# A change to a kernel

A Trainium2 kernel in raw Bass. Each change is traced through the code before it is run; then its result is given, and at the end why.

## The inputs

From the reference program:

~~~python
kernel_name = 'mk_vit_tower_d2_tok_img512_r4_e273f9'
~~~

The reference program's inputs, by name, type and shape:

~~~text
x: float32 [128, 2, 104, 104]
L0_tok_gamma: float32 [10, 104, 104]
L0_tok_beta: float32 [10, 104, 104]
L0_tok_W: float32 [128, 10, 8, 8]
L0_tok_b: float32 [128]
L0_attn_positions: float32 [256, 128]
L0_attn_scales: float32 [256]
L0_attn_values: float32 [256, 128]
L0_attn_W_out: float32 [128, 128]
L0_attn_b_out: float32 [128]
L0_ffn_weight: float32 [128, 128]
L1_ffn_router_w: float32 [64, 128]
L1_ffn_bias: float32 [64]
L1_ffn_shared_w_gate: float32 [2, 64, 128]
L1_ffn_shared_w_up: float32 [2, 64, 128]
L1_ffn_shared_w_down: float32 [2, 128, 64]
L1_ffn_w_gate: float32 [64, 64, 128]
L1_ffn_w_up: float32 [64, 64, 128]
L1_ffn_w_down: float32 [64, 128, 64]
~~~

## The kernel

This version passes the check below. Parts that the changes do not touch are left out, as marked.

~~~python
from contextlib import ExitStack
import concourse.bass as bass
from concourse import mybir
ALU = mybir.AluOpType
ACT = mybir.ActivationFunctionType
AX = mybir.AxisListType
F32 = mybir.dt.float32
BF16 = mybir.dt.bfloat16
I32 = mybir.dt.int32
U32 = mybir.dt.uint32
RMAX = bass.bass_isa.ReduceOp.max
B, CH, S, PATCH, HP = 128, 2, 104, 8, 4
NI = S // PATCH
T = NI * NI
D = 128
NCTX = 5
K = CH * PATCH * PATCH
N = B * T
TG = 4
GA = -(-T // TG)
NN = 256
LN_EPS, TOK_EPS = 1e-5, 1e-7
FP8_MAX = 448.0
NPIX = float(2 * NCTX * S * S)
NPAD = NPIX - 2.0 * (S * S + 4 * (S - HP) ** 2)
ROUND = 1.5 * 2.0 ** 20
MINEXP = 2.0 ** -6
TINY = 1e-30
SCALE = 1.0 / 512.0 ** 0.5
NE, F, TOPK = 64, 64, 6
CAP = int(N * TOPK * 2.0 / NE)
CR = -(-CAP // 128) * 128 + 128
ZR = NE * CR
XI = D
XG = XI + 8
XD = XG + TOPK
# ... lines 37 to 42 stand in the diff
EARLY = TG * GSTEPS[0][1]
M0 = (TOPK * EARLY - NE + 1) // TG * TG
NT = -(-(TOPK * T + NE - 1) // TG) * TG
Q0, NQ = M0 // TG, NT // TG
QS = -(-(TOPK * EARLY + NE) // TG)
SUMS = QS + 10
KEPT = 7
def after(eng, sem, value):
    if not isinstance(value, int) or value > 0:
        eng.wait_ge(sem, value)
def stretch(eng, begin, end, lo, hi, period, do):
    a, b = max(begin, lo), min(end, hi)
    a, b = a + -a % period, b - b % period
    if b - a < 2 * period:
        a = b = end
    for s in range(begin, a):
        do(s // period, s % period)
    if b > a:
        with eng.Fori(a // period, b // period) as i:
            for u in range(period):
                do(i, u)
    for s in range(b, end):
        do(s // period, s % period)
def do_parts(parts, first, stop, slots, period, i, u):
    for lag, fn in parts:
        g = period * i + (u - lag)
        if not isinstance(g, int) or first <= g < stop:
            fn(g, (u - lag) % slots, (period // slots) * i + (u - lag) // slots)
def pipeline(eng, first, stop, parts, slots=2, begin=None, end=None):
    longest = max(lag for lag, _ in parts)
    begin = first if begin is None else begin
# ... lines 74 to 85 left out
            if not isinstance(s, int) or start <= s < start + EVERY * sums_stop:
                do_parts(sums, 0, GSTEPS[0][1], 2, period // EVERY, i, c)
        do_parts(parts, 0, stop, slots, period, i, u)
    stretch(eng, begin, end, start + EVERY * (max(lag for lag, _ in sums) + 2),
            min(stop - 1, start + EVERY * min(sums_stop, GSTEPS[0][1])), period, do)
def place_of(r, late):
    return late + 3 * (r // 2) + 2 * (r % 2)
def braid(eng, begin, end, late, parts, r_first, r_stop):
    nb, period = B // 2, 6
    def do(i, u):
        third, m = (u - late) % 3, (u - late) // 3
        c = 2 * m + (third == 2)
        for kind, lag, fn in parts:
            if kind == 'b':
                g = period * i + (u - lag)
                if not isinstance(g, int) or 0 <= g < nb:
                    fn(g, (u - lag) % 2, 3 * i + (u - lag) // 2)
            elif third != 1:
                g = 4 * i + (c - lag)
                if not isinstance(g, int) or r_first <= g < r_stop:
                    fn(g, (c - lag) % 4, i + (c - lag) // 4)
    longest = max([lag for kind, lag, fn in parts if kind == 'r'])
    stretch(eng, begin, end, place_of(max(r_first + longest, 4 + longest), late), min(nb, place_of(r_stop, late)),
            period, do)
def halves(fn):
    return lambda g, slot, rnd: fn(g, slot % 2, 2 * rnd + slot // 2)
def tiles_of(g, total=T):
    return min(TG, total - TG * g) if isinstance(g, int) else TG
def build(nc, io):
    def dram(name, shape):
        return nc.dram_tensor(name, shape, F32, kind="Internal").ap()
# ... lines 117 to 125 stand in the diff
            return c.enter_context(nc.sbuf_tensor(name, shape, dt))
        def sem(name):
            return ctx.enter_context(nc.semaphore(name))
        bank = [ctx.enter_context(nc.psum_tensor(f"bank{i}", [128, 512], F32)) for i in range(4)]
        wide = [ctx.enter_context(nc.psum_tensor(f"wide{i}", [128, 1024], F32)) for i in range(2)]
        ident = sb("ident", [128, 128])
        identb = sb("identb", [128, 128], BF16)
        ones = sb("ones", [128, 128])
        onesb = sb("onesb", [128, 128], BF16)
        before = sb("before", [128, 128])
        beforeb = sb("beforeb", [128, 128], BF16)
        eps_ln = sb("eps_ln", [128, 1])
        tenth = sb("tenth", [128, 1])
        wq = sb("wq", [128, 128], BF16)
        fscale = sb("fscale", [128, 4])
        mur = sb("mur", [128, B, 2, 2])
        front(nc, io, sb, bank, wide, dict(
            ident=ident, identb=identb, ones=ones, onesb=onesb, before=before, beforeb=beforeb,
            eps_ln=eps_ln, tenth=tenth, wq=wq, fscale=fscale, mur=mur), h1d, gbd, ytk)
        back(nc, io, sb, sem, bank, wide, dict(
            ident=ident, identb=identb, ones=ones, onesb=onesb, before=before, beforeb=beforeb,
            wq=wq, fscale=fscale, mur=mur, eps_ln=eps_ln), h1d, h3d, h4d, xed, ytk, out)
def front(nc, io, sb0, bank, wide, c, h1d, gbd, ytk):
    used = []
    def sem(name):
        used.append(nc.alloc_semaphore(name=name))
        return used[-1]
    with ExitStack() as ctx:
        def sb(name, shape, dt=F32):
            return sb0(name, shape, dt, ctx)
        ident, ones, onesb = c["ident"], c["ones"], c["onesb"]
# ... lines 157 to 180 left out
        mstdT = sb("mstdT", [18, 128], BF16)
        eps_tok = sb("eps_tok", [128, 1])
        tiny = sb("tiny", [128, 1])
        gbs = sb("gbs", [128, 2, 2, D])
        gparts = sb("gparts", [128, 2, 6, D], BF16)
        xs = sb("xs", [128, 2, TG, NCTX, 128])
        weff = sb("weff", [128, 2, TG, NCTX, 128])
        gbx = sb("gbx", [18, 2, TG * D], BF16)
        bst = sb("bst", [128, TG, 6])
        mv = sb("mv", [128, 2, TG, 2])
        std = sb("std", [128, 2, TG])
        rs0 = sb("rs0", [128, 2, TG])
        vr = sb("vr", [128, TG])
        xsq = sb("xsq", [128, 2, TG])
        xh = sb("xh", [128, 2, TG, D])
        xT = sb("xT", [128, TG, D])
        big = sb("big", [128, 6 * TG * NN])
        d2, lnr, rr = (big[:, i * TG * NN:(i + 1) * TG * NN].rearrange("p (j n) -> p j n", j=TG) for i in range(3))
        lg = big[:, 3 * TG * NN:5 * TG * NN].rearrange("p (s j n) -> p s j n", s=2, j=TG)
        mn = sb("mn", [128, 2, TG])
        zz = sb("zz", [128, 2, TG])
        rz = sb("rz", [128, TG])
        eT = big[:, 5 * TG * NN:6 * TG * NN].rearrange("p (j d) -> p j d", d=128)
        bst1 = sb("bst1", [128, TG, 6])
        mvs = sb("mvs", [128, TG, 2])
        mv1 = sb("mv1", [128, T, 2])
        hmax = sb("hmax", [128, T])
        hmin = sb("hmin", [128, T])
        hstd = sb("hstd", [128, T])
        am = sb("am", [128, 8])
        am2 = sb("am2", [128, 2])
# ... lines 212 to 218 stand in the diff
        s_w = sem("s_w")
        s_first = sem("s_first")
        s_gpart = sem("s_gpart")
        s_pq = sem("s_pq")
        s_const = sem("s_const")
        s_fix = sem("s_fix")
        s_vc = sem("s_vc")
        s_sq = sem("s_sq")
        s_sh = sem("s_sh")
        s_var = sem("s_var")
        s_mstd = sem("s_mstd")
        s_mT = sem("s_mT")
        s_gb = sem("s_gb")
        s_gbs = sem("s_gbs")
        s_gbo = sem("s_gbo")
        s_psq = sem("s_psq")
        s_psp = sem("s_psp")
        s_ps3 = sem("s_ps3")
        s_v2 = sem("s_v2")
        def begin_sp(sp):
            w = CH * S * S // 4
            def image(i):
                sp.dma_start(H[:, i * w:(i + 1) * w], io["ximg"][:, i * w:(i + 1) * w]).then_inc(s_img[i], 16)
            image(0)
            for dst, src in ((w5, "w5"), (gam, "gam"), (bet, "bet")):
                sp.dma_start(dst[:, :, :], io[src]).then_inc(s_first, 16)
            sp.dma_start(tokb[:, :], io["tokb"]).then_inc(s_first, 16)
            for i in range(1, 4):
                image(i)
            for dst, src in ((post, "post"), (valt, "valt"), (wot, "wot"), (bout, "bout"), (wffn, "wffn")):
                sp.dma_start(dst[:, :], io[src]).then_inc(s_w, 16)
# ... lines 250 to 261 left out
        def constants(g):
# ... lines 263 to 274 left out
            g.affine_select(out=ident[:, :], in_=ident[:, :], compare_op=ALU.not_equal, fill=1.0, base=0,
                            pattern=[[-1, 128]], channel_multiplier=1).then_inc(s_fix, 1)
            g.affine_select(out=c["before"][:, :], in_=c["before"][:, :], compare_op=ALU.is_ge, fill=1.0,
                            base=0, pattern=[[-1, 128]], channel_multiplier=1).then_inc(s_fix, 1)
# ... lines 279 to 301 left out
        def weigh(v, link, base, dst):
            link(v.tensor_reduce(part[:, 30:31], part[:, base:base + 4], AX.X, ALU.add))
            link(v.tensor_reduce(part[:, 31:32], part[:, base + 4:base + 8], AX.X, ALU.add))
            link(v.tensor_reduce(part[:, 32:33], part[:, base + 8:base + 12], AX.X, ALU.add))
# ... lines 306 to 309 left out
            def link(ins):
                count[0] += 1
                ins.then_inc(s_vc, 1)
                v.wait_ge(s_vc, count[0])
# ... lines 314 to 444 left out
        with nc.Block() as block:
            @block.sync
            def _(sp):
                begin_sp(sp)
                def load_x(g, slot, rnd):
                    nj = tiles_of(g)
                    after(sp, conv_done, g - 1)
                    sp.dma_start(xs[:, slot, 0:nj, :, :], io["xcol"][:, bass.ds(TG * g, nj), :, :])\
                        .then_inc(xs_in[slot], 16)
                def load_gb(g, slot, rnd):
                    nj = tiles_of(g)
                    sp.dma_start(gbx[:, slot, 0:nj * D], gbd[:, bass.ds(TG * D * g, nj * D)])\
                        .then_inc(gb_in[slot], 16)
                def clear(g, slot, rnd):
                    nj = tiles_of(g)
                    sp.dma_start(ytz[:, bass.ds(TG * TOPK * D * g, nj * TOPK * D)].rearrange("p (j n) -> p j n", n=384),
                                 zeros[:, :].unsqueeze(1).to_broadcast([128, 2 * nj, 384])).then_inc(yt_zero, 16)
                def store(g, slot, rnd):
                    nj = tiles_of(g)
                    sp.wait_ge(h1_ready, g + 1)
                    sp.dma_start(h1d[:, bass.ds(TG * g, nj), :], tok[:, bass.ds(TG * g, nj), :])\
# ... lines 466 to 478 left out
            def _(p):
                constants(p)
                p.wait_ge(s_first, 64)
                def fold(g, slot, rnd):
                    nj = tiles_of(g)
                    after(p, conv_done, g - 1)
                    for j in range(nj):
                        for k0, k1 in ((0, 3), (3, NCTX)):
                            ins = p.tensor_tensor(
                                weff[:, slot, j, k0:k1, :], w5[:, k0:k1, :],
                                gam[:, bass.ds(TG * g + j, 1), k0:k1].rearrange("p o c -> p (o c)").unsqueeze(2)
# ... lines 490 to 572 left out
            def _(a):
                def copy_h0(g, slot, rnd):
                    a.wait_ge(conv_done, g + 1)
                    nj = tiles_of(g)
                    a.activation(tok[:, bass.ds(TG * g, nj), :], psY[slot][:, 0:nj * D].rearrange("p (j d) -> p j d", d=D),
# ... lines 578 to 634 left out
            def _(v):
# ... lines 636 to 644 left out
                def stats0(g, slot, rnd):
                    v.wait_ge(h0_ready, g + 1)
                    stats(lambda j: tok[:, bass.ds(TG * g + j, 1), :].rearrange("p o d -> p (o d)"), bst,
                          lambda j: mv[:, slot, j, :], tiles_of(g), bn0, mv0, g)
                def normalise0(g, slot, rnd):
# ... lines 650 to 652 left out
                    for j in range(nj):
                        last = v.tensor_scalar(xh[:, slot, j, :], tok[:, bass.ds(TG * g + j, 1), :].rearrange("p o d -> p (o d)"),
                                               mv[:, slot, j, 0:1], rs0[:, slot, j:j + 1], ALU.subtract, ALU.mult)
                    last.then_inc(xh_ready, 1)
                    v.scalar_tensor_tensor(vr[:, 0:nj], mv[:, slot, 0:nj, 1], float(D), rs0[:, slot, 0:nj],
# ... lines 658 to 674 left out
                def residual(g, slot, rnd):
# ... lines 676 to 680 left out
                    for j in range(nj):
                        t = tok[:, bass.ds(TG * g + j, 1), :].rearrange("p o d -> p (o d)")
                        last = v.scalar_tensor_tensor(t, psO[:, j * D:(j + 1) * D], rz[:, j:j + 1], t, ALU.mult, ALU.add)
                    last.then_inc(h1_ready, 1)
                def stats1(g, slot, rnd):
                    nj = tiles_of(g)
                    v.wait_ge(h1_ready, g + 1)
                    here = tok[:, bass.ds(TG * g, nj), :]
                    v.tensor_reduce(hmax[:, bass.ds(TG * g, nj)], here, AX.X, ALU.max)
                    v.tensor_reduce(hmin[:, bass.ds(TG * g, nj)], here, AX.X, ALU.min)
                    stats(lambda j: tok[:, bass.ds(TG * g + j, 1), :].rearrange("p o d -> p (o d)"), bst1,
                          lambda j: mvs[:, j, :], nj, bn1, mvs_ready, g)
                    v.wait_ge(mvs_ready, g + 1)
                    v.tensor_reduce(mv1[:, bass.ds(TG * g, nj), :], mvs[:, 0:nj, :].unsqueeze(3), AX.X, ALU.max)\
# ... lines 695 to 700 left out
                def link(ins):
                    count[0] += 1
                    ins.then_inc(s_vf, 1)
                    v.wait_ge(s_vf, count[0])
# ... lines 705 to 737 left out
def quantise(v, link, src, scale, tmp, mag, dst):
    link(v.tensor_scalar(tmp, src, scale, FP8_MAX, ALU.mult, ALU.min))
    link(v.tensor_scalar(mag.bitcast(I32), tmp.bitcast(I32), 0x7F800000, None, ALU.bitwise_and))
# ... lines 741 to 743 left out
def back(nc, io, sb0, sem, bank, wide, c, h1d, h3d, h4d, xed, ytk, out):
    ident, identb, ones, onesb = c["ident"], c["identb"], c["ones"], c["onesb"]
    before, beforeb, wq, fscale, mur = c["before"], c["beforeb"], c["wq"], c["fscale"], c["mur"]
    NB = B // 2
    GR = GA
    ES = 4
    EI = 8
    C1 = GSTEPS[0][1]
    early = ExitStack()
    def sb(name, shape, dt=F32):
        return sb0(name, shape, dt)
    def sb_early(name, shape, dt=F32):
        return sb0(name, shape, dt, early)
    def entries(engine, table, first, count, top):
        return nc.values_load_multi_w_load_instructions(
            table[0:1, bass.ds(first, count)], engines=[engine], min_val=0, max_val=top,
            skip_runtime_bounds_check_because="the chip computes the table and keeps it within the bounds")[1]
    wgu = sb("wgu", [128, NE, 2 * F])
    wdt = sb("wdt", [F, NE, D])
    rwt = sb("rwt", [128, NE])
    rbias = sb("rbias", [128, NE])
    sgu = sb("sgu", [128, 4 * F])
    sdt = sb("sdt", [128, D])
    zrow = sb("zrow", [128, XW])
    h3s = sb("h3s", [128, 4, TG, D])
    xr = sb("xr", [128, 4, TG, XW])
    xri = xr[:, :, :, :].bitcast(U32)
    mask = sb("mask", [128, TG, NE], BF16)
    taken = sb("taken", [128, NE])
    taken1 = sb("taken1", [128, NE])
    first1 = sb("first1", [128, NE])
    h4 = sb("h4", [128, 2, TG, D])
    eiota = sb("eiota", [NE + 1, 2], I32)
    iiota = sb("iiota", [NE + 1, M0], I32)
    it = sb("it", [NE + 1, M0])
    itin = sb("itin", [NE + 1, M0])
    oh = sb("oh", [NE + 1, M0])
    col = sb("col", [NE + 1, 32])
    coli = sb("coli", [NE, 2], I32)
    firsti = sb("firsti", [128, NE], I32)
    tin = sb("tin", [1, NT], I32)
    texp = sb("texp", [1, NT], I32)
    ttail = sb("ttail", [1, NE], I32)
    texpb = sb("texpb", [128, NT])
    jki = sb("jki", [128, TG * TOPK], I32)
# ... lines 789 to 794 stand in the diff
    mrs = sb_early("mrs", [128, 2, 8])
    sdb = sb_early("sdb", [128, 4])
    rb = sb_early("rb", [128, 4])
    xq = sb_early("xq", [128, 4, D])
    qmag = sb_early("qmag", [128, 4, D])
    xqb = sb_early("xqb", [128, 4, D], BF16)
    xqT = sb_early("xqT", [128, 4, D], BF16)
    h2 = sb_early("h2", [128, 2, 4, D])
    bstc = sb_early("bstc", [128, 4, 6])
    mvc = sb_early("mvc", [128, 4, 2])
    xn = sb_early("xn", [128, 2, 4, D])
    zsum = sb_early("zsum", [128, 2, 4])
    xnT = sb_early("xnT", [128, 2, T + 1])
    e0 = sb_early("e0", [128, 2, T + 1])
    e1 = sb_early("e1", [128, 2, T + 1])
    rzb = sb_early("rzb", [128, 4])
    h3 = sb_early("h3", [128, 2, 4, D])
    bstd = sb_early("bstd", [128, TG, 6])
    mvd = sb_early("mvd", [128, TG, 2])
    rc = sb_early("rc", [128, TG])
    sdc = sb_early("sdc", [128, TG])
    x4T = sb_early("x4T", [128, TG, D])
    lo = sb_early("lo", [128, TG, NE + 2])
    lr = sb_early("lr", [128, TG, NE + 2])
    t8 = sb_early("t8", [128, TG, 8])
    top1 = sb_early("top1", [128, 2, TG])
    slotm = sb_early("slotm", [128, TG, NE])
    valid = sb_early("valid", [128, TG, NE])
    dest = sb_early("dest", [128, TG, NE])
    dk = sb_early("dk", [128, TG, 8])
    zk = sb_early("zk", [128, TG, TOPK])
    ex = sb_early("ex", [128, TG, NE])
    zz = sb_early("zz4", [128, TG])
    d6 = sb_early("d6", [128, TG, TOPK])
    e6 = sb_early("e6", [128, TG, TOPK])
# ... lines 830 to 836 left out
    xin = sb("xin", [128, ES, TG, XW])
    xini = xin[:, :, :, :].bitcast(U32)
    xeT = sb("xeT", [128, 2, TG, 128])
    the = sb("the", [128, 2, TG, F])
# ... lines 841 to 843 left out
    yo = sb("yo", [128, ES, TG, D])
    match = sb("match", [128, TG, TOPK])
    found = sb("found", [128, TG, 2, TOPK])
    gi = sb("gi", [128, EI, TG, 2])
    idxy = sb("idxy", [128, EI, TG], I32)
    yg = sb("yg", [128, 2, TG, TOPK, D])
# ... lines 850 to 852 left out
    for name in ("s_wt", "s_ws", "s_zr", "s_c", "upto_r", "s_c2", "s_h1",
# ... lines 854 to 860 left out
                 "xet_done", "xeT_r", "geu_done", "the_r", "ae_r", "hh_r", "ht_done", "hT_r", "dn_done", "match_r", "found_r", "gi_r", "idxy_r", "yo_r",
# ... lines 862 to 866 left out
    h4_out = [sem(f"h4_out{i}") for i in range(2)]
    scat = [sem(f"scat{i}") for i in range(4)]
    xin_in = [sem(f"xin_in{i}") for i in range(ES)]
    yo_out = [sem(f"yo_out{i}") for i in range(ES)]
    yg_in = [sem(f"yg_in{i}") for i in range(2)]
    h4_in = [sem(f"h4_in{i}") for i in range(2)]
    ot_out = [sem(f"ot_out{i}") for i in range(2)]
    pQT = bank[0][:, 0:256].bitcast(BF16)
    pF = bank[1]
    pX = (bank[0][:, 256:256 + T], bank[2][:, 2 * T:3 * T])
    pS0, pS1 = bank[2], bank[3]
    pP, rA = wide[0][:, 0:512], wide[0][:, 512:1024]
    rB, rC = wide[1][:, 0:512], wide[1][:, 512:1024]
    LATE = 5
    FILLED = 3
    WHOLE = (0, place_of(GA, LATE) + 1, LATE)
    CUT = place_of(GSTEPS[0][1], LATE) + 1
    eT_ = (bank[0], bank[2])
    eG = (bank[1], bank[3])
    eH = (wide[0][:, 0:512], wide[0][:, 512:1024])
    eO = (wide[1][:, 0:512], wide[1][:, 512:1024])
    SP, PE = mybir.EngineType.SP, mybir.EngineType.PE
    with nc.Block() as block:
        @block.gpsimd
        def _(p):
            p.memset(h1s[:, :, :, :], 0.0).then_inc(n["s_h1"], 1)
            p.memset(zrow[:, :], 0.0).then_inc(n["s_c"], 1)
            p.tensor_tensor(uptob[:, :], beforeb[:, :], identb[:, :], ALU.add).then_inc(n["upto_r"], 1)
            p.iota(jki[:, :], [[1, TG * TOPK]], base=-int(OUTSIDE), channel_multiplier=0)
            p.memset(lo[:, :, :], BIG)
            p.memset(taken[:, :], 0.0)
# ... lines 898 to 903 stand in the diff
                nj = tiles_of(g)
                p.wait_ge(n["row_r"], g + 1)
                p.wait_ge(n["goal_r"], g + 1)
                p.wait_ge(n["idx_r"], g + 1)
                p.nop(nofuse=True)
                for j in range(nj):
# ... lines 910 to 916 stand in the diff
                p.nop(nofuse=True)
# ... lines 918 to 924 stand in the diff
        @block.sync
        def _(sp):
            def load_h1(g, slot, rnd):
                after(sp, n["h2_r"], g - 1)
                src = h1d[bass.ds(2 * g, 2), :, :].rearrange("b t d -> t b d")
                sp.dma_start(h1s[:, slot, 0:4:2, :], src[0:HALF[0]]).then_inc(h1_in[slot], 16)
                sp.dma_start(h1s[0:HALF[1], slot, 1:4:2, :], src[HALF[0]:T]).then_inc(h1_in[slot], 16)
            def store_h3(g, slot, rnd):
                sp.wait_ge(n["h3_r"], g + 1)
                dst = h3d[bass.ds(2 * T * g, 2 * T), :].rearrange("(b t) d -> t b d", t=T)
                sp.dma_start(dst[0:HALF[0]], h3[:, slot, 0:4:2, :]).then_inc(h3_out[slot], 16)
                sp.dma_start(dst[HALF[0]:T], h3[0:HALF[1], slot, 1:4:2, :]).then_inc(h3_out[slot], 16)
            sp.wait_ge(n["s_h1"], 1)
            def load_h3(g, slot, rnd):
                nj = tiles_of(g)
                last = 3 * (slot // 2) + 2 + slot % 2
                for p in range(2):
                    stored = 3 * rnd + (last - p) // 2 + 1
                    sp.wait_ge(h3_out[p], 32 * (min(stored, NB // 2) if isinstance(stored, int) else stored))
                after(sp, n["h4_r"], g - 3)
                sp.dma_start(h3s[:, slot, 0:nj, :],
                             h3d[bass.ds(TG * 128 * g, nj * 128), :].rearrange("(p j) d -> p j d", p=128))\
                    .then_inc(h3_in[slot], 16)
            def store_h4(g, slot, rnd):
                nj = tiles_of(g)
                sp.wait_ge(n["h4_r"], g + 1)
                sp.dma_start(h4d[bass.ds(TG * 128 * g, nj * 128), :].rearrange("(p j) d -> p j d", p=128),
                             h4[:, slot, 0:nj, :]).then_inc(h4_out[slot], 16)
            def load_weights(g, slot, rnd):
                sp.dma_start(wgu[:, bass.ds(g, 1), :], io["wgu"][:, bass.ds(g, 1), :]).then_inc(n["s_wt"], 16)
                sp.dma_start(wdt[:, bass.ds(g, 1), :], io["wdt"][:, bass.ds(g, 1), :]).then_inc(n["s_wt"], 16)
            load_h1(0, 0, 0)
            load_h1(1, 1, 0)
            for dst, src in ((rwt, io["rwt"]), (sgu, io["sgu"]), (sdt, io["sdt"])):
                sp.dma_start(dst[:, :], src).then_inc(n["s_ws"], 16)
            sp.dma_start(rbias[:, :], io["rbias"].rearrange("o e -> (o e)").partition_broadcast(128)).then_inc(n["s_ws"], 16)
            sp.wait_ge(n["s_c"], 1)
            sp.dma_start(xed[ZR:ZR + 128, :], zrow[:, :]).then_inc(n["s_zr"], 16)
            braid(sp, 2, place_of(GR + 2, LATE) + 1, LATE,
                  [('b', 0, load_h1), ('b', 2, load_weights), ('b', 3, store_h3), ('r', 3, halves(store_h4)), ('r', 0, load_h3)], 0, GR)
            def load_rows(q, slot, rnd):
                rows = entries(SP, tin, TG * q, TG, ZR)
                after(sp, n["xet_done"], q - ES + 1)
                after(sp, n["found_r"], q - ES + 1)
                for j, row in enumerate(rows):
                    sp.dma_start(xin[:, slot, j, :], xed[bass.ds(row, 128), :]).then_inc(xin_in[slot], 16)
            def load_y(g, slot, rnd, kept=False):
# ... lines 972 to 978 stand in the diff
                sp.dma_start(h4s[:, slot, 0:nj, :],
                             h4d[bass.ds(TG * 128 * g, nj * 128), :].rearrange("(p j) d -> p j d", p=128))\
                    .then_inc(h4_in[slot], 16)
            def store_out(g, slot, rnd):
                nj = tiles_of(g)
                sp.wait_ge(n["ot_r"], g + 1)
                sp.dma_start(out[bass.ds(TG * 128 * g, nj * 128), :].rearrange("(p j) d -> p j d", p=128),
                             ot[:, slot, 0:nj, :]).then_inc(ot_out[slot], 16)
            def scattered_up_to(groups):
                for k in range(4):
                    sp.wait_ge(scat[k], 16 * TOPK * sum(tiles_of(g) for g in range(k, groups, 4)))
            def spread_up_to(stop):
                for k in range(ES):
                    sp.wait_ge(yo_out[k], 16 * TG * len(range(k, stop, ES)))
            sp.wait_ge(n["tab_ready"], 2)
            sp.wait_ge(n["s_zr"], 16)
            scattered_up_to(C1)
            rows = [(0, load_rows)]
            pipeline(sp, 0, NQ, rows, ES, end=2 * ES)
            def zero_tail(q, slot, rnd):
                row, = entries(SP, ttail, q - 2 * ES, 1, ZR - 128)
                sp.dma_start(xed[bass.ds(row, 128), :], zrow[:, :]).then_inc(n["tail_z"], 16)
            pipeline(sp, 0, NQ, rows + [(0, zero_tail)], ES, begin=2 * ES, end=2 * ES + NE)
            pipeline(sp, 0, NQ, rows, ES, begin=2 * ES + NE, end=Q0)
            sp.wait_ge(n["tail_z"], 16 * NE)
            scattered_up_to(GR)
            pipeline(sp, 0, NQ, rows, ES, begin=Q0, end=SUMS)
            spread_up_to(QS)
            sp.wait_ge(h4_out[0], 16 * (-(-GR // 2)))
            sp.wait_ge(h4_out[1], 16 * (GR // 2))
            move_sums = [(0, load_y), (2, store_out)]
            weave(sp, SUMS, NQ, NQ, rows, ES, SUMS, move_sums, NS)
# ... lines 1011 to 1022 left out
        def _(pe):
# ... lines 1024 to 1061 left out
            def turn_r(g, slot, rnd):
                pe.wait_ge(n["x4_r"], g + 1)
                after(pe, n["h4_r"], g)
                for j in range(tiles_of(g)):
                    last = pe.transpose(rA[:, j * 128:(j + 1) * 128], xr[:, slot, j, 0:D], ident[:, :])
# ... lines 1067 to 1109 left out
            def up(q, slot, rnd):
# ... lines 1111 to 1114 left out
                for j, e in enumerate(experts):
                    last = pe.matmul(eG[slot % 2][:, j * 128:(j + 1) * 128], xeT[:, slot % 2, j, :],
                                     wgu[:, bass.ds(e, 1), :].rearrange("p o f -> p (o f)"), start=True, stop=True)
# ... lines 1118 to 1125 left out
            def down(q, slot, rnd):
# ... lines 1127 to 1130 left out
                for j, e in enumerate(experts):
                    last = pe.matmul(eO[slot % 2][:, j * D:(j + 1) * D], hT[:, slot % 2, j, :],
                                     wdt[:, bass.ds(e, 1), :].rearrange("p o f -> p (o f)"), start=True, stop=True)
# ... lines 1134 to 1169 left out
            pipeline(pe, 0, NQ, [(0, turn_e), (1, up), (3, down), (2, turn_hh)], ES)
        @block.scalar
        def _(a):
# ... lines 1173 to 1192 left out
            def norm_q(g, slot, rnd):
                a.wait_ge(h1_in[slot], 32 * (rnd + 1))
                a.activation(mrs[:, slot, :], mur[:, bass.ds(2 * g, 2), :, :].rearrange("p i h m -> p (i h m)"), ACT.Copy)\
# ... lines 1196 to 1243 left out
            def copy_y(q, slot, rnd):
                a.wait_ge(n["dn_done"], q + 1)
                a.wait_ge(n["gi_r"], q + 1)
                if not isinstance(q, int) or q >= ES:
                    a.wait_ge(yo_out[slot % ES], 16 * TG * (2 * rnd + slot // ES))
                for j in range(TG):
                    last = a.activation(yo[:, slot % ES, j, :], eO[slot % 2][:, j * D:(j + 1) * D], ACT.Copy,
                                        scale=gi[:, slot, j, 0:1])
# ... lines 1252 to 1256 left out
        def _(v):
# ... lines 1258 to 1271 left out
            def quant(g, slot, rnd):
# ... lines 1273 to 1275 left out
                v.tensor_scalar(qmag[:, :, :].bitcast(I32), xq[:, :, :].bitcast(I32), 0x7F800000, None,
# ... lines 1277 to 1321 left out
            def norm(g, slot, rnd):
                nj = tiles_of(g)
                scattered(g, slot, rnd)
                for j in range(nj):
                    last = v.tensor_scalar(xr[:, slot, j, 0:D], h3s[:, slot, j, :], mvd[:, j, 0:1], rc[:, j:j + 1],
                                           ALU.subtract, ALU.mult)
                last.then_inc(n["x4_r"], 1)
            def scattered(g, slot, rnd):
                if not isinstance(g, int) or g >= 4:
                    v.wait_ge(scat[slot], 16 * TOPK * TG * rnd)
            def choose(g, slot, rnd):
# ... lines 1333 to 1349 left out
                v.tensor_tensor(d6[:, 0:nj, :], t8[:, 0:nj, 2:8],
                                top1[:, slot % 2, 0:nj].unsqueeze(2).to_broadcast([128, nj, TOPK]), ALU.add).then_inc(n["d6_r"], 1)
                v.wait_ge(n["rep_r"], g + 1)
                v.tensor_scalar(mask[:, 0:nj, :], lr[:, 0:nj, 0:NE], -BIG / 2, None, ALU.is_le).then_inc(n["mask_r"], 1)
            def silu_gate(g, slot, rnd):
                nj = tiles_of(g)
                v.wait_ge(n["th_r"], g + 1)
                after(v, n["hs_r"], g)
                v.scalar_tensor_tensor(sa[:, 0:nj, :], th[:, 0:nj, :], 1.0,
                                       rC[:, 0:nj * 128].rearrange("p (j f) -> p j f", j=nj), ALU.add, ALU.mult)\
                    .then_inc(n["sa_r"], 1)
            def silu_up(g, slot, rnd):
                nj = tiles_of(g)
                v.wait_ge(n["up_done"], g + 1)
                after(v, n["sh_done"], g)
                v.tensor_tensor(hs[:, 0:nj, :], sa[:, 0:nj, :], rC[:, 0:nj * 128].rearrange("p (j f) -> p j f", j=nj),
                                ALU.mult).then_inc(n["hs_r"], 1)
            def place(g, slot, rnd):
                nj = tiles_of(g)
                v.wait_ge(n["cum_done"], g + 1)
                after(v, n["taken_r"], g)
                v.tensor_tensor(slotm[:, 0:nj, :], rB[:, 256:256 + nj * NE].rearrange("p (j e) -> p j e", j=nj),
                                taken[:, :].unsqueeze(1).to_broadcast([128, nj, NE]), ALU.add).then_inc(n["slot_r"], 1)
                v.wait_ge(n["slot_r"], g + 1)
                v.tensor_tensor(taken[:, :], taken[:, :], rB[:, 0:NE], ALU.add).then_inc(n["taken_r"], 1)
                v.scalar_tensor_tensor(valid[:, 0:nj, :], slotm[:, 0:nj, :], float(CAP), mask[:, 0:nj, :],
                                       ALU.is_lt, ALU.mult).then_inc(n["valid_r"], 1)
                v.tensor_tensor(dest[:, 0:nj, :], slotm[:, 0:nj, :],
                                first1[:, :].unsqueeze(1).to_broadcast([128, nj, NE]), ALU.add).then_inc(n["dest0_r"], 1)
                v.wait_ge(n["dest0_r"], g + 1)
                v.wait_ge(n["valid_r"], g + 1)
                v.tensor_tensor(dest[:, 0:nj, :], dest[:, 0:nj, :], valid[:, 0:nj, :], ALU.mult).then_inc(n["dest_r"], 1)
                v.wait_ge(n["dest_r"], g + 1)
                v.nop(nofuse=True)
                for j in range(nj):
# ... lines 1385 to 1391 stand in the diff
                                       ALU.add, ALU.add).then_inc(n["idx_r"], 1)
            def denominator(g, slot, rnd):
                nj = tiles_of(g)
                v.wait_ge(n["ex_r"], g + 1)
                v.nop(nofuse=True)
                for j in range(nj):
                    last = v.max_index(xri[:, slot, j, XI:XI + 8], t8[:, j, :], lo[:, j, :])
                last.then_inc(n["which_r"], 1)
                v.wait_ge(n["e6_r"], g + 1)
                v.tensor_reduce(s6[:, 0:nj], e6[:, 0:nj, :], AX.X, ALU.add).then_inc(n["s6_r"], 1)
                v.wait_ge(n["s6_r"], g + 1)
                v.scalar_tensor_tensor(den[:, 0:nj], zz[:, 0:nj], 1e-9, s6[:, 0:nj], ALU.mult, ALU.add)\
                    .then_inc(n["den_r"], 1)
                v.wait_ge(n["den_r"], g + 1)
                v.reciprocal(rden[:, 0:nj], den[:, 0:nj]).then_inc(n["rden_r"], 1)
                v.tensor_scalar(xr[:, slot, 0:nj, XD:XW], jk[:, 0:nj, :], token[:, 0:1], None, ALU.add).then_inc(n["goal_r"], 1)
                v.wait_ge(n["goal_r"], g + 1)
                v.tensor_scalar(token[:, :], token[:, :], float(TG * TOPK), None, ALU.add).then_inc(n["token_r"], 1)
                v.wait_ge(n["rden_r"], g + 1)
                v.scalar_tensor_tensor(xr[:, slot, 0:nj, XG:XD], e6[:, 0:nj, :], 0.5,
                                       rden[:, 0:nj].unsqueeze(2).to_broadcast([128, nj, TOPK]), ALU.mult, ALU.mult)\
                    .then_inc(n["row_r"], 1)
            def shared_out(g, slot, rnd):
                nj = tiles_of(g)
                half, pairs = slot % 2, 2 * rnd + slot // 2
                v.wait_ge(n["sh_done"], g + 1)
                if not isinstance(g, int) or g >= 2:
                    v.wait_ge(h4_out[half], 16 * pairs)
                v.scalar_tensor_tensor(h4[:, half, 0:nj, :], rA[:, 0:nj * D].rearrange("p (j d) -> p j d", j=nj), 0.25,
                                       h3s[:, slot, 0:nj, :], ALU.mult, ALU.add).then_inc(n["h4_r"], 1)
            def link_to(name):
                count = [0]
                def link(ins):
                    count[0] += 1
                    ins.then_inc(n[name], 1)
                    v.wait_ge(n[name], count[0])
                return link
            link = link_to("s_c2")
            C = NE
            def constants():
                v.wait_ge(n["s_c"], 2)
                link(v.tensor_copy(col[:, 12:13], eiota[:, 0:1]))
                link(v.tensor_scalar(col[0:C, 5:6], col[0:C, 12:13], float(CR), None, ALU.mult))
                link(v.memset(col[C:C + 1, 12:13], 0.0))
                link(v.memset(col[C:C + 1, 2:3], 128.0 * 16384))
                link(v.memset(col[C:C + 1, 18:19], 128.0 * 16384))
# ... lines 1438 to 1443 stand in the diff
                link(v.tensor_scalar(itin[:, 0:width], it[:, 0:width], start, None, ALU.is_ge))
                link(v.scalar_tensor_tensor(oh[:, 0:width], it[:, 0:width], end, itin[:, 0:width], ALU.is_lt, ALU.mult))
                if pad:
                    link(v.memset(it[C:C + 1, 0:width], 0.0))
                link(v.scalar_tensor_tensor(itin[:, 0:width], it[:, 0:width], base, oh[:, 0:width], ALU.add, ALU.mult))
                return v.tensor_scalar(oh[:, 0:width], oh[:, 0:width], col[:, 12:13], None, ALU.mult)
            def counted(ready, done):
                v.wait_ge(n["taken_r"], GR)
                v.wait_ge(n["h4_r"], GR)
                v.nop(nofuse=True).then_inc(n[ready], 1)
                v.wait_ge(n[done], 1)
                link(v.tensor_scalar(col[0:C, 7:8], rB[0:C, 0:1], float(CAP), None, ALU.min))
            def tables_early():
                link(v.tensor_copy(it[:, :], iiota[:, :]))
                counted("early_v", "early_p")
                link(v.tensor_scalar(coli[:, 0:1], col[0:C, 7:8], 0.0, None, ALU.add))
                link(v.tensor_scalar(coli[:, 1:2], coli[:, 0:1], 7, None, ALU.logical_shift_right))
                link(v.tensor_copy(col[0:C, 1:2], coli[:, 1:2]))
                v.tensor_scalar(col[0:C, 2:3], col[0:C, 1:2], 128.0, None, ALU.mult).then_inc(n["early_v"], 1)
                v.wait_ge(n["early_v"], 2)
                v.wait_ge(n["early_p"], 2)
                link(v.tensor_copy(col[:, 14:15], rB[0:C + 1, 128:129]))
                link(v.tensor_tensor(col[:, 3:4], col[:, 14:15], col[:, 2:3], ALU.add))
                link(v.tensor_tensor(col[0:C, 8:9], col[0:C, 5:6], col[0:C, 14:15], ALU.subtract))
                rows_of(M0, col[:, 14:15], col[:, 3:4], col[:, 8:9], True).then_inc(n["early_v"], 1)
                for step, dst in ((3, texp), (4, tin)):
                    v.wait_ge(n["early_p"], step)
                    for i, w in enumerate(range(0, M0, 512)):
                        m = min(512, M0 - w)
                        if dst is texp:
                            link(v.tensor_copy(texpb[:, w:w + m], (rA, rC)[i][:, 0:m]))
# ... lines 1475 to 1498 left out
                link(v.tensor_tensor(col[:, 28:31], col[:, 20:23], col[:, 16:19], ALU.add))
                link(v.tensor_tensor(col[0:C, 2:3], col[0:C, 5:6], col[0:C, 20:21], ALU.subtract))
                link(v.tensor_tensor(col[0:C, 6:7], col[0:C, 5:6], col[0:C, 16:17], ALU.add))
                link(v.tensor_tensor(col[0:C, 3:4], col[0:C, 6:7], col[0:C, 21:22], ALU.subtract))
                link(v.tensor_tensor(col[0:C, 6:7], col[0:C, 6:7], col[0:C, 17:18], ALU.add))
                link(v.tensor_tensor(col[0:C, 4:5], col[0:C, 6:7], col[0:C, 22:23], ALU.subtract))
                for part in range(3):
                    if part:
                        v.wait_ge(n["late_p"], 2 + part)
                    rows_of(m, col[:, 20 + part:21 + part], col[:, 28 + part:29 + part], col[:, 2 + part:3 + part],
                            part == 2).then_inc(n["late_v"], 1)
                    v.wait_ge(n["late_v"], 3 + part)
                v.wait_ge(n["late_p"], 5)
                link(v.tensor_copy(texp[:, M0:NT], rA[0:1, 0:m]))
                link(v.tensor_copy(texpb[:, M0:NT], rA[:, 0:m]))
                link(v.tensor_copy(tin[:, M0:NT], rC[0:1, 0:m]))
                link(v.tensor_copy(ttail[:, :], rB[0:1, 192:192 + NE]))
                v.nop(nofuse=True).then_inc(n["tab_ready"], 1)
            def pick(q, slot, rnd):
                v.wait_ge(xin_in[slot % ES], 64 * (2 * rnd + slot // ES + 1))
                after(v, n["found_r"], q)
                v.tensor_tensor(match[:, :, :], xini[:, slot % ES, :, XI + 2:XG],
                                texpb[:, bass.ds(TG * q, TG)].unsqueeze(2).to_broadcast([128, TG, TOPK]), ALU.is_equal)\
                    .then_inc(n["match_r"], 1)
                v.wait_ge(n["match_r"], q + 1)
                after(v, n["gi_r"], q)
                v.tensor_tensor(found[:, :, :, :], xin[:, slot % ES, :, XG:XW].rearrange("p j (a k) -> p j a k", a=2),
                                match[:, :, :].unsqueeze(2).to_broadcast([128, TG, 2, TOPK]), ALU.mult).then_inc(n["found_r"], 1)
                v.wait_ge(n["found_r"], q + 1)
                after(v, n["yo_r"], q - EI + 1)
                v.tensor_reduce(gi[:, slot, :, :], found[:, :, :, :], AX.X, ALU.add).then_inc(n["gi_r"], 1)
# ... lines 1530 to 1536 stand in the diff
                v.wait_ge(n["the_r"], q + 1)
                after(v, n["hh_r"], q)
                v.scalar_tensor_tensor(ae[:, :, :], the[:, half, :, :], 1.0, gu[:, :, 0:F], ALU.add, ALU.mult)\
                    .then_inc(n["ae_r"], 1)
                v.wait_ge(n["ae_r"], q + 1)
                after(v, n["ht_done"], q - 1)
                v.tensor_tensor(hh[:, half, :, :], ae[:, :, :], gu[:, :, F:2 * F], ALU.mult).then_inc(n["hh_r"], 1)
            def copy_hT(q, slot, rnd):
                v.wait_ge(n["ht_done"], q + 1)
                after(v, n["dn_done"], q - 1)
                v.tensor_copy(hT[:, slot % 2, :, :].rearrange("p j d -> p (j d)"), eH[slot % 2][0:F, :])\
                    .then_inc(n["hT_r"], 1)
            order = [('b', 1, ffn_out), ('r', 1, halves(silu_gate)), ('b', 0, quant), ('r', 0, stats_r), ('b', 1, root_x),
                     ('r', 0, root_r), ('b', 1, norm_x), ('b', 2, attn_out), ('r', 1, choose), ('r', 1, halves(silu_up)),
                     ('r', 1, place), ('r', 1, denominator), ('r', 0, norm), ('r', 1, shared_out)]
            braid(v, 0, FILLED, LATE, order, 0, GR)
            constants()
            braid(v, FILLED, CUT, LATE, order, 0, GR)
            v.wait_ge(n["taken_r"], C1)
            link(v.tensor_copy(taken1[:, :], taken[:, :]))
            braid(v, CUT, WHOLE[1], LATE, order, 0, GR)
            tables_early()
            tables_late()
            def add_up(g, slot, rnd):
                nj = tiles_of(g)
                y = yg[:, slot, 0:nj, :, :]
                kept = isinstance(g, int) and C1 <= g < C1 + KEPT
                own = h4k[:, g - C1, 0:nj, :] if kept else h4s[:, slot, 0:nj, :]
                v.wait_ge(yg_in[slot], 16 * (rnd + 1))
                for j in range(nj):
                    last = v.tensor_tensor(y[:, j, 0:3, :], y[:, j, 0:3, :], y[:, j, 3:6, :], ALU.add)
# ... lines 1568 to 1637 left out
~~~

## The check

Each version is built for the chip and then run in the instruction-level simulator with its race detector on. The run must end, and the outputs must be finite and agree with the reference within bounds. A version can fail by a data race, a semaphore race, a deadlock, NaN or inf, wrong values, a read of memory that it has not written, or a refusal by the build. The simulator fills memory that was never written with NaN and refuses most reads of bytes that still belong to an earlier tile.

## Change 1, to the kernel above

~~~diff
--- before.py
+++ after.py
@@ -37,6 +37,8 @@
 XW = XD + TOPK
 NY = T * TOPK
 OUTSIDE = float(2 ** 20)
+SPILL_X = 4 * TG * TOPK
+SPILL_Y = 8 * TG
 BIG = 1e30
 HALF = (128, T - 128)
 GSTEPS = ((0, 32), (32, GA))
@@ -117,9 +119,9 @@
     h1d = dram("h1d", (B, T, D))
     h3d = dram("h3d", (N, D))
     h4d = dram("h4d", (N, D))
-    ytk = dram("ytk", (128 * NY, D))
+    ytk = dram("ytk", (128 * (NY + SPILL_Y), D))
     gbd = nc.dram_tensor("gbd", (18, T * D), BF16, kind="Internal").ap()
-    xed = dram("xed", (ZR + 128, XW))
+    xed = dram("xed", (ZR + 128 * (1 + SPILL_X), XW))
     out = io["out"].rearrange("b t d -> (b t) d")
     with ExitStack() as ctx:
         def sb(name, shape, dt=F32, c=ctx):
@@ -212,7 +214,7 @@
         qtmp = sb("qtmp", [128, D])
         qm = sb("qm", [128, D])
         zeros = sb("zeros", [128, 384])
-        ytz = ytk[:, :].rearrange("(p n) d -> p (n d)", p=128)
+        ytz = ytk[0:128 * NY, :].rearrange("(p n) d -> p (n d)", p=128)
         s_img = [sem(f"s_img{i}") for i in range(4)]
         s_zero = sem("s_zero")
         yt_zero = sem("yt_zero")
@@ -789,6 +791,10 @@
     jk = sb("jk", [128, TG, TOPK])
     token = sb("token", [128, 1])
     tokeni = sb("tokeni", [128, 1], I32)
+    spilli = sb("spilli", [128, SPILL_X + SPILL_Y], I32)
+    spill = sb("spill", [128, SPILL_X + SPILL_Y])
+    spill_x = spill[:, 0:SPILL_X].rearrange("p (s j k) -> p s j k", s=4, j=TG)
+    spill_y = spill[:, SPILL_X:SPILL_X + SPILL_Y].rearrange("p (s j) -> p s j", j=TG)
     idxs = sb("idxs", [128, 4, TG, TOPK], I32)
     uptob = sb("uptob", [128, 128], BF16)
     h1s = sb_early("h1s", [128, 2, 4, D])
@@ -898,6 +904,8 @@
             p.memset(col[:, :], 0.0)
             p.iota(eiota[:, :], [[0, 2]], base=0, channel_multiplier=1)
             p.iota(tokeni[:, :], [[0, 1]], base=0, channel_multiplier=NY)
+            p.iota(spilli[:, 0:SPILL_X], [[128, SPILL_X]], base=ZR + 129, channel_multiplier=1)
+            p.iota(spilli[:, SPILL_X:SPILL_X + SPILL_Y], [[128, SPILL_Y]], base=128 * NY, channel_multiplier=1)
             p.iota(firsti[:, :], [[CR, NE]], base=1, channel_multiplier=0)
             p.iota(iiota[:, :], [[128, M0]], base=0, channel_multiplier=0).then_inc(n["s_c"], 1)
             def scatter(g, slot, rnd):
@@ -910,7 +918,7 @@
                     for k in range(TOPK):
                         p.indirect_dma_start(
                             xed[:, :], bass.IndirectOffsetOnAxis(ap=idxs[:, slot, j, k:k + 1], axis=0),
-                            xr[:, slot, j, :], None, bounds_check=ZR - 1, oob_is_err=False).then_inc(scat[slot], 16)
+                            xr[:, slot, j, :], None).then_inc(scat[slot], 16)
             def spread(q, slot, rnd):
                 p.wait_ge(n["idxy_r"], q + 1)
                 p.wait_ge(n["yo_r"], q + 1)
@@ -918,7 +926,7 @@
                 for j in range(TG):
                     p.indirect_dma_start(
                         ytk[:, :], bass.IndirectOffsetOnAxis(ap=idxy[:, slot, j:j + 1], axis=0),
-                        yo[:, slot % ES, j, :], None, bounds_check=128 * NY - 1, oob_is_err=False)\
+                        yo[:, slot % ES, j, :], None)\
                         .then_inc(yo_out[slot % ES], 16)
             pipeline(p, 0, GR, [(0, scatter)], 4)
             pipeline(p, 0, NQ, [(0, spread)], EI)
@@ -972,7 +980,7 @@
                 nj = tiles_of(g)
                 after(sp, n["ot_r"], g - 1)
                 sp.dma_start(yg[:, slot, 0:nj, :, :],
-                             ytk[:, :].rearrange("(p t k) d -> p t k d", p=128, k=TOPK)[:, bass.ds(TG * g, nj), :, :])\
+                             ytk[0:128 * NY, :].rearrange("(p t k) d -> p t k d", p=128, k=TOPK)[:, bass.ds(TG * g, nj), :, :])\
                     .then_inc(yg_in[slot], 16)
                 if kept:
                     return
@@ -1385,7 +1393,8 @@
                     last = v.max(dk[:, j, :], dest[:, j, :])
                 last.then_inc(n["dk_r"], 1)
                 v.wait_ge(n["dk_r"], g + 1)
-                v.tensor_scalar(zk[:, 0:nj, :], dk[:, 0:nj, 0:TOPK], 0.0, float(ZR + 1), ALU.is_equal, ALU.mult)\
+                v.scalar_tensor_tensor(zk[:, 0:nj, :], dk[:, 0:nj, 0:TOPK], 0.0, spill_x[:, slot, 0:nj, :],
+                                       ALU.is_equal, ALU.mult)\
                     .then_inc(n["zk_r"], 1)
                 v.wait_ge(n["zk_r"], g + 1)
                 v.scalar_tensor_tensor(idxs[:, slot, 0:nj, :], dk[:, 0:nj, 0:TOPK], -1.0, zk[:, 0:nj, :],
@@ -1438,6 +1447,7 @@
                 link(v.memset(col[C:C + 1, 8:9], float(ZR)))
                 link(v.memset(col[C:C + 1, 4:5], float(ZR)))
                 link(v.tensor_copy(token[:, :], tokeni[:, :]))
+                link(v.tensor_copy(spill[:, :], spilli[:, :]))
                 link(v.tensor_copy(jk[:, :, :].rearrange("p j k -> p (j k)"), jki[:, :]))
                 link(v.tensor_copy(first1[:, :], firsti[:, :]))
             def rows_of(width, start, end, base, pad):
@@ -1530,7 +1540,7 @@
                 v.wait_ge(n["gi_r"], q + 1)
                 if not isinstance(q, int) or q >= EI:
                     v.wait_ge(yo_out[slot % ES], 16 * TG * (2 * rnd + slot // ES - 1))
-                v.tensor_scalar(idxy[:, slot, :], gi[:, slot, :, 1], OUTSIDE, None, ALU.add).then_inc(n["idxy_r"], 1)
+                v.scalar_tensor_tensor(idxy[:, slot, :], gi[:, slot, :, 1], OUTSIDE, spill_y[:, slot, :], ALU.add, ALU.min).then_inc(n["idxy_r"], 1)
             def act_e(q, slot, rnd):
                 half = slot % 2
                 gu = eG[half][:, :].rearrange("p (j f) -> p j f", j=TG)
~~~

### Trace

1. The diff, hunk by hunk.
 - Constants: `SPILL_X = 4 * TG * TOPK` = 96, `SPILL_Y = 8 * TG` = 32.
 - DRAM: `ytk` grows to 128*(NY+32) rows, `xed` to ZR+128*97 rows.
 - `ytz` is now built from `ytk[0:128 * NY, :]`.
 - New SBUF: `spilli` (int32) and `spill` (fp32), each [128, 128], with views `spill_x` and `spill_y`.
 - Pool: two `iota` into `spilli`.
 - `scatter` and `spread` lose `bounds_check` and `oob_is_err`.
 - `load_y` reads `ytk[0:128 * NY, :]`.
 - `zk` becomes a `scalar_tensor_tensor` with `spill_x`.
 - `constants()` gains one linked copy into `spill`.
 - `idxy` becomes a `scalar_tensor_tensor` with `spill_y`.

2. Numbers. S=104 gives NI=13, T=169, N=21632, GA=43, the last group having one tile. CAP=4056, CR=4096+128=4224, ZR=270336. NY=1014, 128*NY=129792, NT=1080, NQ=270.

3. Do the views have the right shape? `spill[:, 0:96]` as (s j k) with s=4, j=4 gives k=6=TOPK. `spill[:, 96:128]` as (s j) with j=4 gives s=8=EI. `place` appears in `order` without `halves`, so its slot is 0..3. `idxy[:, slot, :]` and `gi[:, slot, :, :]` already use slots 0..7. The views match both index buffers.

4. Who writes `spill` before its first read? Pool runs both iotas before `p.iota(iiota...).then_inc(n["s_c"], 1)`. `s_c` has one earlier increment, from `zrow`, so `v.wait_ge(n["s_c"], 2)` needs the last iota. The Trainium skill warns that Pool instructions are no barrier between Q7 cores. However, each core takes its instructions in order, and the instruction completes only when all eight cores are done with writes drained. The two iotas precede the counted one on every core, so `spilli` is whole at 2. `link(v.tensor_copy(spill[:, :], spilli[:, :]))` then waits on its own increment, which covers the same-engine read-after-write.

5. Could `place` run before `constants()`? `braid(v, 0, FILLED, LATE, ...)` covers s=0,1,2. Row group 0 sits at `place_of(0, 5)` = 5, and `place` has lag 1, which puts it later still. `constants()` runs after s=2, so `spill` is ready at the first `zk`.

6. Does the extra link upset `s_c2`? `link_to` counts its own increments and waits for the running total, so the added link shifts all later targets together. No printed line on another engine waits on `s_c2`. Some Pool, PE and ACT lines are left out and cannot be checked.

7. Scatter indices by hand. Is a dropped entry sent where intended? For dk=0, zk = 1 * spill_x = ZR+129+128c+p, and the index is dk + (-1) + zk = ZR+128+128c+p. With c=0, p=0 it is 270464; with c=95, p=127 it is ZR+12415 = 282751. `xed` has ZR+12416 = 282752 rows, so the last index is the last row. For dk>0, zk=0 and the index is dk-1, as before. Every value is below 2^24, thus exact in fp32. Removing `bounds_check` therefore exposes no index outside the tensor.

8. Do spill rows of `xed` touch the rows read? `load_rows` has `top` ZR and reads 128 rows, at most ZR..ZR+127, which are the `zrow` padding. Spill begins at ZR+128. `zero_tail` is capped at ZR-128. The regions are disjoint, and no printed read reaches a spill row.

9. Can two scatter DMAs write one spill row unordered? Within a slot each (j, k, p) has its own row. Group g and g+4 share rows. For g=4, `norm` runs `scattered`: `v.wait_ge(scat[0], 16 * 6 * 4 * 1)` = 384, exactly the 24 DMAs of group 0. Vector later increments `idx_r`, and Pool waits `idx_r` ≥ 5 before issuing. At g=40 the wait is 3840, the total of groups 0,4,...,36. Group 42 has nj=1 and uses slot 2 after round 10's wait. Full counts are used and the next group's DMAs cannot be issued earlier, so the reuse is ordered. The increments per DMA are unchanged, so `scattered_up_to` still adds up.

10. Spread indices. `jk` holds j*6+k-2^20 and `token` holds p*1014+24g. A matched row has gi[...,1] = destination - 2^20; adding `OUTSIDE` gives a destination in 0..129791. `spill_y` starts at 129792, so `min` keeps the destination. An unmatched row has gi = 0, the sum is 1048576, and `min` picks spill: 129792+128c+p, at most 129792+4095 = 133887. `ytk` has 128*1046 = 133888 rows. In bounds to the last row. A zero row whose indices match expert 0 sums zero goal fields, so it also goes to spill.

11. Can two spreads collide on a spill row? q and q+8 share rows. For q=8, the printed wait before `idxy` is `yo_out[0]` ≥ 16*4*(2*1+0-1) = 64, all four DMAs of q=0. `copy_y` also waits `yo_out[0]` ≥ 128, the spreads q=0 and q=4, before `yo_r`. `spread` waits on both `idxy_r` and `yo_r`. A middle trip, q=20 (slot 4, rnd 2, yo slot 0): the first wait is 64*(4+1-1)=256, covering q=0,4,8,12, so q=12 has landed. For q=269 (slot 5, rnd 33) the same formula covers q=261. Ordered.

12. Does `load_y` overlap late spill writes? Its source is `ytk[0:128 * NY, :]`, rearranged with p=128 and k=6, so t=169. Spill rows lie beyond it. Without the slice the rearrangement would have 133888 rows and a wrong partition stride; the slice keeps 1014 rows per p. `ytz` is sliced likewise, so `clear` still zeroes exactly the rows read.

13. Operand legality. `zk` uses inputs [128, nj, 6] all in SBUF at partition 0, with ops `is_equal` then `mult`. `idxy` takes strided `gi`, an immediate and `spill_y` [128,4], with `add` then `min` and an int32 output as before. No quadrant mismatch arises. The iotas write int32 of at most 282752. The indirect DMA keeps its four positional arguments.

14. Space: 2*128*4 = 1 KiB per partition. The total cannot be formed, since several allocations are left out, so no sum decides it.

15. Are the waits around the replaced instructions intact? `dk_r` is waited on before `zk`, `zk_r` before `idxs`, and `gi_r` before `idxy`; each keeps a single increment.

16. Weighing. No fault was found. The riskiest new access is the repeated spill row in DRAM across slot rounds. For `xed` it is closed by `v.wait_ge(scat[slot], 16 * TOPK * TG * rnd)`, and for `ytk` by the `yo_out` waits. What remains is the unseen SBUF total and unseen uses of `s_c2`. The forecast is a pass.

Verdict before the run: it passes the check (chance of passing: 89 in 100).

### Result

The version passed the check. It also gave the right result on a Trainium2 chip.

## Why change 1 passed

A near version failed with a data race:

~~~text
RaceCondition: Single-core race (core 0)
WRITE(xed) without proper synchronization with prior op WRITE(xed) that updates scat0 to 2016, but this WRITE only waited on scat0 >= 1920. Both are SDMA packets (numbered per (queue, engine) ring, over the whole run, in the order their producers registered them): prior is packet #485 on SWDGE queue 0 (qPoolDynamic) engine 5; current is packet #491 on SWDGE queue 0 (qPoolDynamic) engine 5: same ring (engine 5), but no packet from #485 up to (not including) #491 carries DMB or WB, and a bit on the later packet itself orders nothing before it. Remedy: DMB or WB on the earlier packet (or one betw [cut]
[cut]
~~~

From that version to this one (the hunks that bear on the fault; one other is left out):

~~~diff
--- before.py
+++ after.py
@@ -38,4 +38,6 @@
 NY = T * TOPK
 OUTSIDE = float(2 ** 20)
+SPILL_X = 4 * TG * TOPK
+SPILL_Y = 8 * TG
 BIG = 1e30
 HALF = (128, T - 128)
@@ -118,7 +120,7 @@
     h3d = dram("h3d", (N, D))
     h4d = dram("h4d", (N, D))
-    ytk = dram("ytk", (128 * NY + 128, D))
+    ytk = dram("ytk", (128 * (NY + SPILL_Y), D))
     gbd = nc.dram_tensor("gbd", (18, T * D), BF16, kind="Internal").ap()
-    xed = dram("xed", (ZR + 256, XW))
+    xed = dram("xed", (ZR + 128 * (1 + SPILL_X), XW))
     out = io["out"].rearrange("b t d -> (b t) d")
     with ExitStack() as ctx:
@@ -790,6 +792,8 @@
     token = sb("token", [128, 1])
     tokeni = sb("tokeni", [128, 1], I32)
-    spilli = sb("spilli", [128, 2], I32)
-    spill = sb("spill", [128, 2])
+    spilli = sb("spilli", [128, SPILL_X + SPILL_Y], I32)
+    spill = sb("spill", [128, SPILL_X + SPILL_Y])
+    spill_x = spill[:, 0:SPILL_X].rearrange("p (s j k) -> p s j k", s=4, j=TG)
+    spill_y = spill[:, SPILL_X:SPILL_X + SPILL_Y].rearrange("p (s j) -> p s j", j=TG)
     idxs = sb("idxs", [128, 4, TG, TOPK], I32)
     uptob = sb("uptob", [128, 128], BF16)
@@ -901,6 +905,6 @@
             p.iota(eiota[:, :], [[0, 2]], base=0, channel_multiplier=1)
             p.iota(tokeni[:, :], [[0, 1]], base=0, channel_multiplier=NY)
-            p.iota(spilli[:, 0:1], [[0, 1]], base=ZR + 129, channel_multiplier=1)
-            p.iota(spilli[:, 1:2], [[0, 1]], base=128 * NY, channel_multiplier=1)
+            p.iota(spilli[:, 0:SPILL_X], [[128, SPILL_X]], base=ZR + 129, channel_multiplier=1)
+            p.iota(spilli[:, SPILL_X:SPILL_X + SPILL_Y], [[128, SPILL_Y]], base=128 * NY, channel_multiplier=1)
             p.iota(firsti[:, :], [[CR, NE]], base=1, channel_multiplier=0)
             p.iota(iiota[:, :], [[128, M0]], base=0, channel_multiplier=0).then_inc(n["s_c"], 1)
@@ -1390,5 +1394,6 @@
                 last.then_inc(n["dk_r"], 1)
                 v.wait_ge(n["dk_r"], g + 1)
-                v.tensor_scalar(zk[:, 0:nj, :], dk[:, 0:nj, 0:TOPK], 0.0, spill[:, 0:1], ALU.is_equal, ALU.mult)\
+                v.scalar_tensor_tensor(zk[:, 0:nj, :], dk[:, 0:nj, 0:TOPK], 0.0, spill_x[:, slot, 0:nj, :],
+                                       ALU.is_equal, ALU.mult)\
                     .then_inc(n["zk_r"], 1)
                 v.wait_ge(n["zk_r"], g + 1)
~~~

The easiest place to break was the DRAM destination of dropped entries. `scatter` issues up to 24 indirect DMAs per group, with no wait between them, and all now write a row even when `dk` is 0.

The near version computed `zk` from `spill[:, 0:1]`, one spill row per partition. Two dropped entries of one partition then wrote the same row of `xed`. Its message fits. 1920 = 5*384 is the count that `scattered` waits for before group 20, and 2016 = 1920 + 6*16 marks that group's sixth DMA (j=0, k=5). The other write waited only for 1920, so it is likely a later DMA of the same group. Sharing engine 5's ring ordered nothing. The message says so, and the Trainium skill's page on DMA says that two DMAs through one engine are not ordered.

Here `spill_x[:, slot, 0:nj, :]`, filled by the iota pattern `[[128, SPILL_X]]`, gives each slot, j, k and partition its own row, from 270464 to 282751 in a tensor of 282752 rows. Reuse by group g+4 is ordered by `v.wait_ge(scat[slot], 16 * TOPK * TG * rnd)`, a full count, and then by `idx_r`. The rule, from the message and that page: DMA writes to the same bytes need a completion wait between them, or distinct destinations.

The trace in hindsight. The forecast was right. Step 9 decided it: "Within a slot each (j, k, p) has its own row", plus the full-count wait of 384 per earlier group. Step 16 names reuse across slot rounds as the riskiest access; the near version's counts point instead to DMAs of one group, a case step 9 also closed.

Step 12 has one false aside: without the slice, "a wrong partition stride". 133888 rows give 1046 per partition, and 1046 is not a multiple of 6, so the `(p t k)` view could not be formed at all (not run).

Steps 6 and 14 rested on left-out lines. The pass settles for the simulator that `s_c2` and the SBUF space are sound, and the chip run gave the right result.

To carry over. When a bounds check that drops indirect DMA writes is replaced by spill rows, check that all scatters in flight together have distinct spill rows, and that each reuse waits for the full count of the earlier writes.
